# A change to a kernel

A Trainium2 kernel in Tile for eight cores. Each change is traced through the code before it is run; then its result is given, and at the end why.

## The inputs

From the reference program:

~~~python
kernel_name = 'mk_early_fusion_d1_tok_img256_r4_aef951'
~~~

The reference program's inputs, by name, type and shape, before any split over the cores:

~~~text
x: bfloat16 [4, 64, 56, 56]
txt: bfloat16 [4, 77, 64]
L0_tok_W1: bfloat16 [576, 64]
L0_tok_b1: bfloat16 [64]
L0_tok_W2: bfloat16 [64, 576]
L0_tok_b2: bfloat16 [576]
L0_tok_W3: bfloat16 [576, 64]
L0_tok_b3: bfloat16 [64]
L0_attn_W_Q: bfloat16 [64, 64]
L0_attn_W_V: bfloat16 [64, 64]
L0_attn_W_O: bfloat16 [64, 64]
L0_ffn_gate_w: bfloat16 [64, 8]
L0_ffn_gate_b: bfloat16 [8]
L0_ffn_W1: bfloat16 [8, 64, 128]
L0_ffn_b1: bfloat16 [8, 128]
L0_ffn_W2: bfloat16 [8, 128, 64]
L0_ffn_b2: bfloat16 [8, 64]
~~~

## The kernel

This version passes the check below. Parts that the changes do not touch are left out, as marked.

~~~python
import math
import numpy as np
import concourse.bass as bass
from concourse import mybir
# ... lines 5 to 10 stand in the diff
T = 3213
NI = 112
NT = 7
NP = NI + NT
NJ = 14
NC = NP * NJ
BOUNDS = [0, 401, 803, 1204, 1606, 2007, 2409, 2810, 3212, 3213]
W57 = 57
NS_SYNC = 7
# ... lines 20 to 25 left out
C_BB = C_BS + NJ
C_B2 = C_BB + NJ
C_HM = C_B2 + NJ
C_END = C_HM + 2
H_TRIG, H_PM, H_IV = 0, 1792, 1792 + 126
H_TRI = H_IV + 19 * NJ
H_END = H_TRI + 128
def input_shard_spec():
    b = ("core_a", "core_b")
    return {"x": (b, None, None, None), "txt": (b, None, None)}
# ... lines 36 to 43 left out
def _tables():
    cols = []
    for lev in range(3):
        bc = 2**lev
        bs = T // bc
        hf = bs // 2
# ... lines 50 to 58 left out
    st = np.array(BOUNDS[:-1])
    en = np.array(BOUNDS[1:])
    g9 = np.arange(9)
    pf, ph = [], []
    for half in range(2):
# ... lines 64 to 84 left out
        rsv = np.zeros((19, NJ, 9))
# ... lines 86 to 121 left out
    hm = np.stack([f[:, C_HM : C_HM + 2] for f in pf])
    return dict(
        pf=np.stack(pf).astype(np.float32),
        ph=np.stack(ph).astype(np.float16),
        hm=hm.astype(np.float32),
        eye=np.eye(128, dtype=np.float32),
    )
def _ns_schedule():
    l, cs = 2e-9, []
    for it in range(17):
# ... lines 132 to 138 left out
        cs.append((a, c))
    return cs
def kernel(tc, ins, outs):
    nc = tc.nc
    out = outs[0]
    tb = {k: nc.inline_tensor(v, name="c_" + k) for k, v in _tables().items()}
    pid = nc.partition_id()
    half = pid % 2
    with (
        tc.tile_pool(name="cst", bufs=1) as cst,
        tc.tile_pool(name="wk", bufs=1) as wk,
        tc.tile_pool(name="ch", bufs=2) as ch,
        tc.tile_pool(name="ps2", bufs=3, space=bass.MemoryType.PSUM) as ps2,
        tc.tile_pool(name="ps1", bufs=2, space=bass.MemoryType.PSUM) as ps1,
    ):
        def pbig(name):
            return ps2.tile([128, 2, 512], F32, name=name, tag="big")
        def pone(name, dt=F32):
            return ps1.tile([128, 512 if dt == F32 else 1024], dt, name=name, tag="one")
        V, G_, S_ = nc.vector, nc.gpsimd, nc.scalar
        mm = nc.tensor.matmul
        x = ins["x"]
# ... lines 161 to 167 stand in the diff
        halo = cst.tile([128, 1, 56], BF16, name="halo")
        for hp in range(2):
            nc.gpsimd.dma_start(out=halo[64 * hp : 64 * hp + 64], in_=x[0, :, bass.ds(28 - half, 1), :])
        hm = cst.tile([128, 2], F32, name="hm")
        nc.gpsimd.dma_start(out=hm[:], in_=tb["hm"][bass.ds(half, 1), :, :].rearrange("a p c -> (a p) c"))
        def load_pairs(eng, dst, src):
            s = src.rearrange("(c k) o -> c (k o)", k=9)
            eng.dma_start(out=dst[0:64].rearrange("p k o -> p (k o)"), in_=s)
            eng.dma_start(out=dst[64:128, 0:8].rearrange("p k o -> p (k o)"), in_=s[:, 64:576])
        w1s = cst.tile([128, 9, 64], BF16, name="w1s")
        load_pairs(nc.scalar, w1s, ins["L0_tok_W1"][:, :])
        w2 = cst.tile([64, 576], BF16, name="w2")
        nc.sync.dma_start(out=w2[:], in_=ins["L0_tok_W2"][:, :])
        b1 = cst.tile([64, 1], BF16, name="b1")
        nc.sync.dma_start(out=b1[:], in_=ins["L0_tok_b1"][:].rearrange("(c o) -> c o", o=1))
        b2r = cst.tile([128, 9], BF16, name="b2r")
        b2v = ins["L0_tok_b2"][:].rearrange("(c k) -> c k", k=9)
# ... lines 185 to 191 stand in the diff
        nc.sync.dma_start(out=txt[:], in_=ins["txt"][0, :, :])
        wv = cst.tile([64, 64], BF16, name="wv")
        nc.sync.dma_start(out=wv[:], in_=ins["L0_attn_W_V"][:, :])
        wo = cst.tile([64, 64], BF16, name="wo")
# ... lines 196 to 201 stand in the diff
        idb = cst.tile([128, 128], BF16, name="idb")
        V.tensor_copy(idb[:], idf[:])
        idh = cst.tile([128, 128], F16, name="idh")
        V.tensor_copy(idh[:], idf[:])
        id2 = cst.tile([64, 2, 64], F32, name="id2")
        G_.tensor_copy(id2[:], idf[0:64, 0:64].unsqueeze(1).to_broadcast([64, 2, 64]))
        NB = 1 + 31 * W57
        dbuf = cst.tile([128, NB], BF16, name="dbuf")
        ebuf = cst.tile([128, NB], BF16, name="ebuf")
# ... lines 211 to 213 left out
        G_.memset(ebuf[:, 0 : 29 * W57].rearrange("p (r c) -> p r c", c=W57)[:, :, 0:3], 0.0)
# ... lines 215 to 217 left out
        G_.tensor_copy(b2s[0:64], b2r[0:64])
        G_.tensor_copy(b2s[64:128, 0:8], b2r[64:128, 0:8])
        b3f = cst.tile([64, 1], F32, name="b3f")
        G_.tensor_copy(b3f[:], b3[:])
        def rows(buf, p0, r0, n, s):
# ... lines 223 to 233 stand in the diff
        CH = 7 * W57
        hT = cst.tile([64, NC + 2], F16, name="hT")
        hTj = hT[:, 0:NC].rearrange("p (j t) -> p j t", t=NP)
        def tok_h1(pr):
            n0 = pr * 2 * CH
            h1p = pbig("h1p")
            for cc in range(2):
                for m, (buf, off, K, tap) in enumerate(pairs):
                    o = off + n0 + cc * CH
                    mm(h1p[0:64, cc, 0:CH], lhsT=w1s[0:K, tap, :], rhs=buf[0:K, o : o + CH], start=(m == 0), stop=(m == 4))
            h1 = ch.tile([64, 2, CH], F16, name="h1")
            V.tensor_scalar(out=h1[:], in0=h1p[0:64, :, 0:CH], scalar1=b1f[:], scalar2=0.0, op0=ALU.add, op1=ALU.max)
            return h1
        def tok_rest(pr, h1):
            n0 = pr * 2 * CH
            hp = pbig("hp")
            def w3(m, ts):
                K, tap = pairs[m][2:]
                for cc in range(2):
                    mm(hp[0:64, cc, 0:CH], lhsT=w3s[0:K, tap, :], rhs=ts[0:K, cc * CH : (cc + 1) * CH], start=(m == 0), stop=(m == 4))
            prev = None
            for m, (buf, off, K, tap) in enumerate(pairs):
                sp = pbig("sp")
                for cc in range(2):
                    mm(sp[0:K, cc, 0:CH], lhsT=w2p[:, tap : tap + K // 64, :].rearrange("p k c -> p (k c)"), rhs=h1[:, cc, :], start=True, stop=True)
                if prev:
                    w3(*prev)
                s = ch.tile([128, 2 * CH], F16, name="s")
                S_.activation(out=s[0:K].rearrange("p (a c) -> p a c", a=2), in_=sp[0:K, :, 0:CH], func=ACT.Sigmoid, bias=b2s[0:K, tap : tap + 1])
                ts = ch.tile([128, 2 * CH], F16, name="ts")
                V.tensor_tensor(out=ts[0:K], in0=s[0:K], in1=buf[0:K, off + n0 : off + n0 + 2 * CH], op=ALU.mult)
                prev = (m, ts)
            w3(*prev)
            for cc in range(2):
                q = (pr * 2 + cc) * 28
                S_.activation(
                    out=hTj[:, :, q : q + 28].rearrange("p j (r u) -> p r u j", u=4),
                    in_=hp[0:64, cc, 0:CH].rearrange("p (r c) -> p r c", c=W57)[:, :, :56].rearrange("p r (u j) -> p r u j", j=NJ),
# ... lines 272 to 279 stand in the diff
        mm(m0[0:64, 0:64], lhsT=wq[:], rhs=wq[:], start=True, stop=True)
        rs_ = wk.tile([64, 1], F32, name="rs_")
        V.tensor_reduce(out=rs_[:], in_=m0[0:64, 0:64], axis=AX.X, op=ALU.add, apply_absolute_value=True)
        nc.tensor.transpose(m0[0:1, 64:128], rs_[:], idf[0:64, 0:64])
        r1 = wk.tile([1, 2], F32, name="r1")
        V.tensor_reduce(out=r1[:, 0:1], in_=m0[0:1, 64:128], axis=AX.X, op=ALU.max)
        V.reciprocal(r1[:, 1:2], r1[:, 0:1])
        ones1 = cst.tile([1, 128], F32, name="ones1")
        G_.memset(ones1[:], 1.0)
        mm(m0[0:64, 128:129], lhsT=ones1[:, 0:64], rhs=r1[:, 1:2], start=True, stop=True)
        alpha = wk.tile([64, 1], F32, name="alpha")
        V.tensor_copy(alpha[:], m0[0:64, 128:129])
        X = wk.tile([64, 64], F32, name="X", tag="X", bufs=2)
        V.tensor_scalar(out=X[:], in0=tA[0:64, 0:64], scalar1=alpha[:], scalar2=None, op0=ALU.mult)
# ... lines 294 to 306 stand in the diff
            NT_ = N[:, 0, :] if sym else N[:, 1, :]
# ... lines 308 to 315 stand in the diff
                V.scalar_tensor_tensor(out=Tt[:, 0:w], in0=N[:, 0:w], scalar=float(-c2 * a), in1=caI[:, 0:w], op0=ALU.mult, op1=ALU.add)
                n2 = pone("n2")
                mm(n2[0:64, 0:64], lhsT=NT_, rhs=N[:, 0, :], start=True, stop=True)
                if w == 2:
                    mm(n2[0:64, 64:128], lhsT=N[:, 0, :], rhs=NT_, start=True, stop=True)
                xp_ = n2
                xo = 128
            else:
                xp_ = pone("xp_")
                xo = 128
            if last:
                mm(xp_[0:64, xo : xo + 64], lhsT=X[:], rhs=NT_, start=True, stop=True)
            else:
                mm(xp_[0:64, xo : xo + 64], lhsT=NT_, rhs=X[:], start=True, stop=True)
            if it == NS_SYNC:
                mm(xp_[0:64, xo + 64 : xo + 128], lhsT=X[:], rhs=NT_, start=True, stop=True)
                XX = wk.tile([64, 2, 64], F32, name="XX")
                V.tensor_copy(XX[:].rearrange("p a c -> p (a c)"), xp_[0:64, xo : xo + 128])
                X = XX[:, 0, :]
                n2 = pone("n2")
                mm(n2[0:64, 0:64], lhsT=XX[:, 1, :], rhs=wqf[:], start=True, stop=True)
                mm(n2[0:64, 64:128], lhsT=wqf[:], rhs=XX[:, 1, :], start=True, stop=True)
                N = wk.tile([64, 2, 64], F32, name="N", tag="N", bufs=2)
                V.scalar_tensor_tensor(out=N[:].rearrange("p a c -> p (a c)"), in0=n2[0:64, 0:128], scalar=float(-c2), in1=caI[:].rearrange("p a c -> p (a c)"), op0=ALU.mult, op1=ALU.add)
                continue
            if not last:
                N = wk.tile([64, 2, 64], F32, name="N", tag="N", bufs=2)
                V.scalar_tensor_tensor(
                    out=N[:, 0:w].rearrange("p a c -> p (a c)"), in0=n2[0:64, 0 : 64 * w], scalar=float(c2 / c),
                    in1=Tt[:, 0:w].rearrange("p a c -> p (a c)"), op0=ALU.mult, op1=ALU.add,
                )
# ... lines 347 to 354 stand in the diff
        nc.gpsimd.dma_start(out=pf[:], in_=tb["pf"][bass.ds(half, 1), :, :].rearrange("a p c -> (a p) c"))
        fw1 = cst.tile([65, 8, 128], BF16, name="fw1")
        nc.gpsimd.dma_start(out=fw1[0:64], in_=ins["L0_ffn_W1"][:, :, :].rearrange("e d h -> d e h"))
        nc.gpsimd.dma_start(out=fw1[64:65], in_=ins["L0_ffn_b1"][:, :].rearrange("(o e) h -> o e h", o=1))
        fw2 = cst.tile([128, 8, 64], BF16, name="fw2")
        nc.gpsimd.dma_start(out=fw2[:], in_=ins["L0_ffn_W2"][:, :, :].rearrange("e h d -> h e d"))
        gw = cst.tile([65, 8], BF16, name="gw")
        nc.gpsimd.dma_start(out=gw[0:64], in_=ins["L0_ffn_gate_w"][:, :])
        nc.gpsimd.dma_start(out=gw[64:65], in_=ins["L0_ffn_gate_b"][:].rearrange("(o e) -> o e", o=1))
        fb2 = cst.tile([8, 64], BF16, name="fb2")
        nc.gpsimd.dma_start(out=fb2[:], in_=ins["L0_ffn_b2"][:, :])
        trig = ph[0:NP, 0:1792].rearrange("p (a j c) -> p a j c", a=2, c=64)
        opm = ph[0:NP, H_PM:H_IV].rearrange("p (j g) -> p j g", g=9)
        iv = ph[0:NP, H_IV:H_TRI].rearrange("p (j g) -> p j g", g=19)
# ... lines 369 to 453 stand in the diff
        stp = pone("stp")
        for jj in range(7):
            mm(stp[0:NP, 2 * NJ + jj : 3 * NJ : 7], lhsT=sqh[:, jj * NP : jj * NP + NP], rhs=o64[:], start=True, stop=True, skip_group_check=True)
        sqf = sqq[:].rearrange("p a c -> p (a c)")
# ... lines 458 to 497 stand in the diff
                mm(sgq[0:9, a * 128 : a * 128 + 128], lhsT=wi[:, j, a, :], rhs=rt[:, j, a].rearrange("p b c -> p (b c)"), start=(j == 0), stop=(j == NJ - 1))
        sgs = wk.tile([9, 2, 2, 64], F32, name="sgs")
        V.tensor_copy(sgs[:].rearrange("p a b c -> p (a b c)"), sgq[0:9, 0:256])
        V.tensor_tensor(out=payload[0:9, 0:128].rearrange("p (a c) -> p a c", a=2), in0=sgs[:, :, 0, :], in1=sgs[:, :, 1, :], op=ALU.add)
        slots = wk.tile([19, 8, 193], F32, name="slots")
        groups = [list(range(8))]
        with tc.collective(replica_groups=groups, shared_outs=[slots[:]], sems=1) as cc:
            (recv,) = cc.sems
            cc.remote_dma_broadcast_einops(slots[:], payload[:], remote_sem=recv, repeat="R p f -> S p R f")
            cc.wait_inc(recv, 16, acquire=[slots[:]])
        A = wk.tile([NP, NJ, 10], F32, name="A")
        dq = wk.tile([NP, NJ, 64], F32, name="dq")
        G_.tensor_tensor(out=dq[:], in0=qk[:, :, 0, :], in1=qk[:, :, 1, :], op=ALU.mult)
        dd = wk.tile([NP, NJ], F32, name="dd")
        V.tensor_reduce(out=dd[:], in_=dq[:], axis=AX.X, op=ALU.add)
        V.tensor_tensor(out=dd[:], in0=dd[:], in1=rqk[:, :, 0], op=ALU.mult)
        V.tensor_tensor(out=A[:, :, 9], in0=dd[:], in1=rqk[:, :, 1], op=ALU.mult)
        rps = pone("rps")
        for j in range(NJ):
            mm(rps[0:NP, 0:130].rearrange("p (a c) -> p a c", a=2), lhsT=tri, rhs=v[:, j, :].unsqueeze(1).to_broadcast([NP, 2, 65]), start=(j == 0), stop=False, skip_group_check=True)
        for j in range(7):
            mm(rps[0:NP, 65:130], lhsT=idh[0:NP, 0:NP], rhs=v[:, j, :], start=False, stop=(j == 6), skip_group_check=True)
        rsb = wk.tile([NP, 2, 65], F16, name="rsb")
        S_.copy(out=rsb[:].rearrange("p a c -> p (a c)"), in_=rps[0:NP, 0:130])
# ... lines 522 to 531 left out
        G_.tensor_scalar(out=o16[:], in0=pf[0:126, C_O126 : C_O126 + NP], scalar1=16.0, scalar2=None, op0=ALU.mult)
        tots = wk.tile([19, 193], F32, name="tots")
        pmv = slots[:].rearrange("p (b h) f -> p b h f", h=2)[:, bass.ds(pid // 2, 1)]
        V.tensor_tensor(out=tots[:].unsqueeze(1), in0=pmv[:, :, 0, :], in1=pmv[:, :, 1, :], op=ALU.add)
# ... lines 536 to 541 left out
        S_.copy(out=kT[:], in_=ftp[0:64, 16:25])
# ... lines 543 to 545 left out
        V.tensor_tensor(out=fbd[:], in0=fr[0:126, 0:9].unsqueeze(1).to_broadcast([126, NJ, 9]), in1=pf[0:126, C_B1 : C_B1 + NJ].unsqueeze(2).to_broadcast([126, NJ, 9]), op=ALU.mult)
        ft = pone("ft")
        mm(ft[0:NP, 0:126], lhsT=pf[0:126, C_O126 : C_O126 + NP], rhs=fbd[:].rearrange("p j g -> p (j g)"), start=True, stop=True)
        V.tensor_scalar(out=A[:, :, 0:9], in0=ft[0:NP, 0:126].rearrange("p (j g) -> p j g", g=9), scalar1=8.0, scalar2=None, op0=ALU.mult)
        sbp = pone("sbp")
        mm(sbp[0:126, 0:65], lhsT=pf[0:19, C_RSV : C_RSV + 126], rhs=tots[:, 128:193], start=True, stop=True)
        mm(sbp[0:126, 65:130], lhsT=pf[0:19, C_RB : C_RB + 126], rhs=tots[:, 128:193], start=True, stop=True)
        sbs = wk.tile([126, 2, 65], F32, name="sbs")
        S_.copy(out=sbs[:].rearrange("p a c -> p (a c)"), in_=sbp[0:126, 0:130])
        bdm = wk.tile([126, 2, NJ, 65], F16, name="bdm")
        for k, cc_ in ((1, C_BB), (0, C_BS)):
            G_.tensor_tensor(
                out=bdm[:, k], in0=sbs[:, k, :].unsqueeze(1).to_broadcast([126, NJ, 65]),
                in1=pf[0:126, cc_ : cc_ + NJ].unsqueeze(2).to_broadcast([126, NJ, 65]), op=ALU.mult,
            )
        for a in range(2):
            mm(Pp[0:NP, a, 0:455], lhsT=o16[:], rhs=bdm[:, 1, a * 7 : a * 7 + 7, :].rearrange("p j c -> p (j c)"), start=False, stop=True, skip_group_check=True)
        def bc10(t):
            return t.unsqueeze(2).to_broadcast([NP, NJ, 10])
# ... lines 565 to 567 left out
        dev = wk.tile([NP, NJ, 10], F32, name="dev")
        var = wk.tile([NP, NJ], F32, name="var")
        mx = wk.tile([NP, NJ], F32, name="mx")
        am = wk.tile([NP, NJ, 10], F32, name="am")
        V.tensor_tensor(out=w10[:], in0=A[:], in1=cn, op=ALU.mult)
        V.tensor_reduce(out=mean[:], in_=w10[:], axis=AX.X, op=ALU.add)
        V.tensor_tensor(out=dev[:], in0=A[:], in1=bc10(mean[:]), op=ALU.subtract)
        V.tensor_tensor(out=w10[:], in0=dev[:], in1=cn, op=ALU.mult)
# ... lines 576 to 592 stand in the diff
        V.reciprocal(Z[:], Z[:])
        V.tensor_tensor(out=Z[:], in0=Z[:], in1=pf[0:NP, C_IN : C_IN + NJ], op=ALU.mult)
        V.tensor_tensor(out=dev[:], in0=dev[:], in1=bc10(Z[:]), op=ALU.mult)
        D = wk.tile([NP, NJ, 9], F16, name="D")
        G_.memset(D[:], 0.0)
        V.tensor_tensor(out=D[:, :, 0:8], in0=dev[:, :, 0:8], in1=pfc(C_MF, 8), op=ALU.mult)
        pcw = wk.tile([NP, NJ, 9], F32, name="pcw")
        V.tensor_tensor(out=pcw[:], in0=dev[:, :, 0:9], in1=pfc(C_OH, 9), op=ALU.mult)
        pc = wk.tile([NP, NJ], F32, name="pc")
        V.tensor_reduce(out=pc[:], in_=pcw[:], axis=AX.X, op=ALU.add)
        dT = pone("dT", F16)
        nc.tensor.transpose(dT[0:126, 0:NP], D[:].rearrange("p j g -> p (j g)"), idh[0:NP, 0:NP])
        dTs = wk.tile([126, NP], F16, name="dTs")
        S_.copy(out=dTs[:], in_=dT[0:126, 0:NP])
        t1 = wk.tile([NP, NJ, 65], F16, name="t1")
        t2 = wk.tile([NP, NJ, 65], F16, name="t2")
        G_.tensor_tensor(out=t2[:], in0=v[:], in1=dev[:, :, 9:10].to_broadcast([NP, NJ, 65]), op=ALU.mult)
        x2 = wk.tile([NP, NJ, 64], F16, name="x2")
        sq = wk.tile([NP, NJ, 64], BF16, name="sq")
        s2 = wk.tile([NP, 2, NJ], F32, name="s2")
        r16 = wk.tile([NP, NJ], F16, name="r16")
        x2h = wk.tile([NP, NJ, 64], F16, name="x2h")
        x2T = wk.tile([65, NC], F16, name="x2T")
        G_.memset(x2T[64:65, :], 1.0)
        for a in range(2):
            js = slice(a * 7, a * 7 + 7)
            V.tensor_tensor(
                out=t1[:, js], in0=Pp[0:NP, a, 0:455].rearrange("p (j c) -> p j c", c=65),
                in1=pc[:, js].unsqueeze(2).to_broadcast([NP, 7, 65]), op=ALU.mult,
            )
        for a in range(2):
            js = slice(a * 7, a * 7 + 7)
            mm(yp[0:NP, a, 0:455], lhsT=dTs[:], rhs=bdm[:, 0, js, :].rearrange("p j c -> p (j c)"), start=False, stop=False, skip_group_check=True)
            mm(yp[0:NP, a, 0:455], lhsT=idh[0:NP, 0:NP], rhs=t1[:, js].rearrange("p j c -> p (j c)"), start=False, stop=False, skip_group_check=True)
            mm(yp[0:NP, a, 0:455], lhsT=idh[0:NP, 0:NP], rhs=t2[:, js].rearrange("p j c -> p (j c)"), start=False, stop=True, skip_group_check=True)
        def yv(a):
            return yp[0:NP, a, 0:455].rearrange("p (j c) -> p j c", c=65)
        for a in range(2):
            js = slice(a * 7, a * 7 + 7)
            m7 = wk.tile([NP, 7], F32, name="m7", bufs=2)
            V.tensor_copy(m7[:], yv(a)[:, :, 64])
# ... lines 634 to 641 stand in the diff
            xp = pone("xp", F16)
# ... lines 643 to 648 stand in the diff
        def bc8(t):
            return t.unsqueeze(2).to_broadcast([NP, NJ, 8])
        g0 = wk.tile([NP, NJ, 8], F32, name="g0")
        lgv = lg[0:NP, 0:112].rearrange("p (j e) -> p j e", e=8)
        gm = wk.tile([NP, NJ], F32, name="gm")
        V.tensor_reduce(out=gm[:], in_=lgv, axis=AX.X, op=ALU.max)
        V.tensor_tensor(out=g0[:], in0=lgv, in1=bc8(gm[:]), op=ALU.subtract)
# ... lines 656 to 662 stand in the diff
        V.tensor_tensor(out=g1[:], in0=g0[:], in1=bc8(gm[:]), op=ALU.is_ge)
        ge = wk.tile([NP, NJ, 8], F32, name="ge")
        V.tensor_scalar(out=ge[:], in0=th[:], scalar1=-1.0, scalar2=1.0, op0=ALU.mult, op1=ALU.add)
        V.reciprocal(ge[:], ge[:])
        V.scalar_tensor_tensor(out=ge[:], in0=th[:], scalar=1.0, in1=ge[:], op0=ALU.add, op1=ALU.mult)
        gz = wk.tile([NP, NJ], F32, name="gz")
        V.tensor_reduce(out=gz[:], in_=ge[:], axis=AX.X, op=ALU.add)
        V.reciprocal(gz[:], gz[:])
        V.tensor_tensor(out=g1[:], in0=g1[:], in1=ge[:], op=ALU.mult)
        cw = wk.tile([NP, NJ, 8], F32, name="cw")
        V.tensor_tensor(out=cw[:], in0=g1[:], in1=bc8(gz[:]), op=ALU.mult)
        cwh = wk.tile([NP, NJ, 8], F16, name="cwh")
        G_.tensor_copy(cwh[:], cw[:])
        cwTp = pone("cwTp", F16)
# ... lines 677 to 702 stand in the diff
            dst = yv(a)[:, jo : jo + nj, 0:64]
# ... lines 704 to 735 stand in the diff
~~~

## The check

Each version is built for the chip and then run in the instruction-level simulator with its race detector on. The run must end, and the outputs must be finite and agree with the reference within bounds. A version can fail by a data race, a semaphore race, a deadlock, NaN or inf, wrong values, a read of memory that it has not written, or a refusal by the build. The simulator fills memory that was never written with NaN and refuses most reads of bytes that still belong to an earlier tile. Tile gives a tile its slot at its first write; tiles of one tag take their slots in the order in which the code first writes them, while other ready work may be reordered; a deadlock over slots is found when the kernel is built.

## Change 1, to the kernel above

~~~diff
--- before.py
+++ after.py
@@ -5,6 +5,7 @@
 F32 = mybir.dt.float32
 F16 = mybir.dt.float16
 BF16 = mybir.dt.bfloat16
+I32 = mybir.dt.int32
 ACT = mybir.ActivationFunctionType
 ALU = mybir.AluOpType
 AX = mybir.AxisListType
@@ -161,7 +162,7 @@
         wq = cst.tile([64, 64], BF16, name="wq")
         nc.sync.dma_start(out=wq[:], in_=ins["L0_attn_W_Q"][:, :])
         idf = cst.tile([128, 128], F32, name="idf")
-        nc.gpsimd.dma_start(out=idf[:], in_=tb["eye"][:, :])
+        nc.sync.dma_start(out=idf[:], in_=tb["eye"][:, :])
         sm_x = cst.tile([128, 28, 56], BF16, name="sm_x")
         nc.scalar.dma_start(out=sm_x[0:64], in_=x[0, :, bass.ds(half * 28, 28), :])
         nc.sync.dma_start(out=sm_x[64:128], in_=x[0, :, bass.ds(half * 28, 28), :])
@@ -185,7 +186,7 @@
         nc.scalar.dma_start(out=b2r[0:64, :], in_=b2v)
         nc.sync.dma_start(out=b2r[64:128, 0:8], in_=b2v[:, 1:9])
         w3s = cst.tile([128, 9, 64], BF16, name="w3s")
-        load_pairs(nc.scalar, w3s, ins["L0_tok_W3"][:, :])
+        load_pairs(nc.sync, w3s, ins["L0_tok_W3"][:, :])
         b3 = cst.tile([64, 1], BF16, name="b3")
         nc.sync.dma_start(out=b3[:], in_=ins["L0_tok_b3"][:].rearrange("(c o) -> c o", o=1))
         txt = cst.tile([77, 64], BF16, name="txt")
@@ -196,6 +197,8 @@
         nc.sync.dma_start(out=wo[:], in_=ins["L0_attn_W_O"][:, :])
         warm = cst.tile([128, 512], BF16, name="warm")
         V.memset(warm[:], 0.0)
+        dum = cst.tile([128, 4], F32, name="dum")
+        S_.activation(out=dum[:, 0:1], in_=warm[:, 0:1], func=ACT.Sigmoid)
         wp = pone("wp")
         for _ in range(9):
             mm(wp[:], lhsT=warm[:, 0:128], rhs=warm[:], start=True, stop=True)
@@ -223,11 +226,11 @@
             a = 1 + r0 * W57 - s
             return buf[p0 : p0 + 64, a : a + n * W57].rearrange("p (r c) -> p r c", c=W57)[:, :, :56]
         V.tensor_copy(rows(dbuf, 0, 1, 28, 0), sm_x[0:64])
-        S_.copy(out=rows(ebuf, 0, 1, 28, 0), in_=sm_x[0:64])
+        V.tensor_copy(rows(ebuf, 0, 1, 28, 0), sm_x[0:64])
         V.tensor_copy(rows(dbuf, 64, 1, 28, 1), sm_x[64:128])
         V.tensor_copy(rows(ebuf, 64, 1, 28, 55), sm_x[64:128])
         for buf, p0, r, s, m in ((dbuf, 0, 0, 0, 0), (ebuf, 0, 0, 0, 0), (dbuf, 64, 0, 1, 0), (dbuf, 0, 29, 0, 1), (dbuf, 64, 29, 1, 1)):
-            G_.tensor_scalar(out=rows(buf, p0, r, 1, s), in0=halo[p0 : p0 + 64], scalar1=hm[p0 : p0 + 64, m : m + 1], scalar2=None, op0=ALU.mult)
+            V.tensor_scalar(out=rows(buf, p0, r, 1, s), in0=halo[p0 : p0 + 64], scalar1=hm[p0 : p0 + 64, m : m + 1], scalar2=None, op0=ALU.mult)
         pairs = [(dbuf, 0, 128, 0), (ebuf, 2, 128, 2), (dbuf, 58, 128, 4), (dbuf, 114, 128, 6), (dbuf, 116, 64, 8)]
         w2p = cst.tile([64, 9, 64], BF16, name="w2p")
         V.tensor_copy(w2p[:], w2[:].rearrange("p (c k) -> p k c", k=9))
@@ -272,8 +275,6 @@
                     func=ACT.Identity,
                     bias=b3f[:],
                 )
-        h1a = tok_h1(0)
-        h1b = tok_h1(1)
         tA = pone("tA", BF16)
         nc.tensor.transpose(tA[0:64, 0:64], wq[:], idb[0:64, 0:64])
         m0 = pone("m0")
@@ -294,13 +295,58 @@
         wqf = cst.tile([64, 64], F32, name="wqf")
         G_.tensor_copy(wqf[:], wq[:])
         cs = _ns_schedule()
-        caI = wk.tile([64, 2, 64], F32, name="caI", bufs=3)
+        cas = []
+        for i, (a, c) in enumerate(cs):
+            w = 1 if i <= NS_SYNC else 2
+            cas.append(wk.tile([64, w, 64], F32, name=f"caI{i}"))
+            G_.tensor_scalar(out=cas[i][:], in0=id2[:, 0:w], scalar1=float(c * a), scalar2=0.0, op0=ALU.mult, op1=ALU.add)
+        caI = cas[0]
         a, c = cs[0]
-        G_.tensor_scalar(out=caI[:], in0=id2[:], scalar1=float(c * a), scalar2=0.0, op0=ALU.mult, op1=ALU.add)
         N = wk.tile([64, 2, 64], F32, name="N", tag="N", bufs=2)
         nal = wk.tile([64, 1], F32, name="nal")
         V.tensor_scalar(out=nal[:], in0=alpha[:], scalar1=float(-c), scalar2=None, op0=ALU.mult)
         V.scalar_tensor_tensor(out=N[:, 0, :], in0=m0[0:64, 0:64], scalar=nal[:], in1=caI[:, 0, :], op0=ALU.mult, op1=ALU.add)
+        cen = cst.tile([64, 64], F32, name="cen")
+        G_.tensor_scalar(out=cen[:], in0=idf[0:64, 0:64], scalar1=1.0, scalar2=-1.0 / 64, op0=ALU.mult, op1=ALU.add)
+        cenh = cst.tile([64, 64], F16, name="cenh")
+        G_.tensor_copy(cenh[:], cen[:])
+        i65 = cst.tile([64, 65], F16, name="i65")
+        G_.memset(i65[:], 1.0 / 64)
+        G_.tensor_copy(i65[:, 0:64], idf[0:64, 0:64])
+        qkw = cst.tile([64, 128], BF16, name="qkw")
+        vw = cst.tile([64, 65], F16, name="vw")
+        woT_p = pone("woT_p", BF16)
+        nc.tensor.transpose(woT_p[0:64, 0:64], wo[:], idb[0:64, 0:64])
+        woT = cst.tile([64, 64], BF16, name="woT")
+        S_.copy(out=woT[:], in_=woT_p[0:64, 0:64])
+        mv_p = pone("mv_p")
+        mm(mv_p[0:64, 0:64], lhsT=wv[:], rhs=woT[:], start=True, stop=True)
+        mv = wk.tile([64, 65], F32, name="mv")
+        S_.copy(out=mv[:, 0:64], in_=mv_p[0:64, 0:64])
+        V.tensor_reduce(out=mv[:, 64:65], in_=mv[:, 0:64], axis=AX.X, op=ALU.add)
+        V.tensor_scalar(out=mv[:, 64:65], in0=mv[:, 64:65], scalar1=1.0 / 64, scalar2=None, op0=ALU.mult)
+        mvc = pone("mvc")
+        mm(mvc[0:64, 0:65], lhsT=cen[:], rhs=mv[:], start=True, stop=True)
+        mm(mvc[0:64, 128:192], lhsT=cen[:], rhs=wqf[:], start=True, stop=True)
+        S_.copy(out=vw[:], in_=mvc[0:64, 0:65])
+        S_.copy(out=qkw[:, 0:64], in_=mvc[0:64, 128:192])
+        tx = pone("tx", BF16)
+        nc.tensor.transpose(tx[0:64, 0:77], txt[:], idb[0:77, 0:77])
+        G_.memset(hTj[:, :, NI:NP], 0.0)
+        G_.memset(hT[:, NC : NC + 2], 0.0)
+        V.tensor_scalar(
+            out=hTj[:, 0:11, NI:NP],
+            in0=tx[0:64, 0:77].rearrange("p (t j) -> p j t", j=11),
+            scalar1=hm[0:64, 0:1], scalar2=None, op0=ALU.mult,
+        )
+        eps = cst.tile([128, 1], F32, name="eps")
+        G_.memset(eps[:], 1e-5)
+        blk = cst.tile([128, 2], BF16, name="blk")
+        G_.memset(blk[:], 0.0)
+        G_.memset(blk[0:64, 0:1], 1.0)
+        G_.memset(blk[64:128, 1:2], 1.0)
+        o64 = cst.tile([128, 2], BF16, name="o64")
+        G_.tensor_scalar(out=o64[:], in0=blk[:], scalar1=1.0 / 64, scalar2=0.0, op0=ALU.mult, op1=ALU.add)
         for it in range(17):
             a, c = cs[it]
             sym = it <= NS_SYNC
@@ -308,8 +354,7 @@
             last = it == 16
             if not last:
                 a2, c2 = cs[it + 1]
-                caI = wk.tile([64, 2, 64], F32, name="caI", bufs=3)
-                G_.tensor_scalar(out=caI[:], in0=id2[:], scalar1=float(c2 * a2), scalar2=0.0, op0=ALU.mult, op1=ALU.add)
+                caI = cas[it + 1]
             w = 1 if it + 1 <= NS_SYNC else 2
             if not last and it != NS_SYNC:
                 Tt = wk.tile([64, 2, 64], F32, name="Tt", bufs=2)
@@ -347,8 +392,9 @@
             X = wk.tile([64, 64], F32, name="X", tag="X", bufs=2)
             V.tensor_copy(X[:], xp_[0:64, xo : xo + 64])
         wkT = X
-        tok_rest(0, h1a)
-        tok_rest(1, h1b)
+        pk = pone("pk")
+        mm(pk[0:64, 0:64], lhsT=cen[:], rhs=wkT[:], start=True, stop=True)
+        S_.copy(out=qkw[:, 64:128], in_=pk[0:64, 0:64])
         ph = cst.tile([128, H_END], F16, name="ph")
         nc.gpsimd.dma_start(out=ph[:], in_=tb["ph"][bass.ds(half, 1), :, :].rearrange("a p c -> (a p) c"))
         pf = cst.tile([128, C_END], F32, name="pf")
@@ -369,85 +415,53 @@
         tri = ph[0:NP, H_TRI : H_TRI + NP]
         def pfc(c0, w):
             return pf[0:NP, c0 : c0 + NJ * w].rearrange("p (j g) -> p j g", g=w)
-        cen = cst.tile([64, 64], F32, name="cen")
-        G_.tensor_scalar(out=cen[:], in0=idf[0:64, 0:64], scalar1=1.0, scalar2=-1.0 / 64, op0=ALU.mult, op1=ALU.add)
-        cenh = cst.tile([64, 64], F16, name="cenh")
-        G_.tensor_copy(cenh[:], cen[:])
-        i65 = cst.tile([64, 65], F16, name="i65")
-        G_.memset(i65[:], 1.0 / 64)
-        G_.tensor_copy(i65[:, 0:64], idf[0:64, 0:64])
-        qkw = cst.tile([64, 128], BF16, name="qkw")
-        vw = cst.tile([64, 65], F16, name="vw")
-        woT_p = pone("woT_p", BF16)
-        nc.tensor.transpose(woT_p[0:64, 0:64], wo[:], idb[0:64, 0:64])
-        woT = cst.tile([64, 64], BF16, name="woT")
-        S_.copy(out=woT[:], in_=woT_p[0:64, 0:64])
-        mv_p = pone("mv_p")
-        mm(mv_p[0:64, 0:64], lhsT=wv[:], rhs=woT[:], start=True, stop=True)
-        mv = wk.tile([64, 65], F32, name="mv")
-        S_.copy(out=mv[:, 0:64], in_=mv_p[0:64, 0:64])
-        V.tensor_reduce(out=mv[:, 64:65], in_=mv[:, 0:64], axis=AX.X, op=ALU.add)
-        V.tensor_scalar(out=mv[:, 64:65], in0=mv[:, 64:65], scalar1=1.0 / 64, scalar2=None, op0=ALU.mult)
-        mvc = pone("mvc")
-        mm(mvc[0:64, 0:65], lhsT=cen[:], rhs=mv[:], start=True, stop=True)
-        mm(mvc[0:64, 128:192], lhsT=cen[:], rhs=wqf[:], start=True, stop=True)
-        S_.copy(out=vw[:], in_=mvc[0:64, 0:65])
-        S_.copy(out=qkw[:, 0:64], in_=mvc[0:64, 128:192])
-        pk = pone("pk")
-        mm(pk[0:64, 0:64], lhsT=cen[:], rhs=wkT[:], start=True, stop=True)
-        S_.copy(out=qkw[:, 64:128], in_=pk[0:64, 0:64])
-        rep8 = cst.tile([8, NJ, 8], BF16, name="rep8")
-        G_.tensor_copy(rep8[:], idb[0:8, 0:8].unsqueeze(1).to_broadcast([8, NJ, 8]))
-        b2p = pone("b2p")
-        mm(b2p[0:112, 0:64], lhsT=rep8[:].rearrange("p j e -> p (j e)"), rhs=fb2[:], start=True, stop=True)
-        b2sb = wk.tile([112, 64], F32, name="b2sb")
-        S_.copy(out=b2sb[:], in_=b2p[0:112, 0:64])
-        b2bd = cst.tile([112, NJ, 64], F16, name="b2bd")
-        G_.tensor_tensor(
-            out=b2bd[:],
-            in0=b2sb[:].unsqueeze(1).to_broadcast([112, NJ, 64]),
-            in1=pf[0:112, C_B2 : C_B2 + NJ].unsqueeze(2).to_broadcast([112, NJ, 64]),
-            op=ALU.mult,
-        )
-        tx = pone("tx", BF16)
-        nc.tensor.transpose(tx[0:64, 0:77], txt[:], idb[0:77, 0:77])
-        G_.memset(hTj[:, :, NI:NP], 0.0)
-        G_.memset(hT[:, NC : NC + 2], 0.0)
-        V.tensor_scalar(
-            out=hTj[:, 0:11, NI:NP],
-            in0=tx[0:64, 0:77].rearrange("p (t j) -> p j t", j=11),
-            scalar1=hm[0:64, 0:1], scalar2=None, op0=ALU.mult,
-        )
-        pw = cst.tile([128, 2], F32, name="pw")
-        G_.memset(pw[:, 0:1], 0.5)
-        G_.memset(pw[:, 1:2], -0.5)
-        blk = cst.tile([128, 2], BF16, name="blk")
-        G_.memset(blk[:], 0.0)
-        G_.memset(blk[0:64, 0:1], 1.0)
-        G_.memset(blk[64:128, 1:2], 1.0)
-        o64 = cst.tile([128, 2], BF16, name="o64")
-        G_.tensor_scalar(out=o64[:], in0=blk[:], scalar1=1.0 / 64, scalar2=0.0, op0=ALU.mult, op1=ALU.add)
+        h1a = tok_h1(0)
+        h1b = tok_h1(1)
+        tok_rest(0, h1a)
+        tok_rest(1, h1b)
+        def rsqrt(xin, shape, name):
+            y = wk.tile(shape, F32, name=name + "y")
+            t = wk.tile(shape, F32, name=name + "t")
+            yi = y[:].bitcast(I32)
+            V.tensor_scalar(out=yi, in0=xin.bitcast(I32), scalar1=1, scalar2=None, op0=ALU.logical_shift_right)
+            V.tensor_scalar(out=yi, in0=yi, scalar1=-1, scalar2=0x5F3759DF, op0=ALU.mult, op1=ALU.add)
+            for _ in range(2):
+                V.tensor_tensor(out=t[:], in0=y[:], in1=y[:], op=ALU.mult)
+                V.scalar_tensor_tensor(out=t[:], in0=t[:], scalar=-0.5, in1=xin, op0=ALU.mult, op1=ALU.mult)
+                V.scalar_tensor_tensor(out=y[:], in0=t[:], scalar=1.5, in1=y[:], op0=ALU.add, op1=ALU.mult)
+            return y
         HC = NC // 2
-        hcp = pbig("hcp")
-        for a in range(2):
-            for k, (c0, n) in enumerate(((0, 417), (417, 416))):
-                mm(hcp[64 * a : 64 * a + 64, k, 0:417], lhsT=cenh[:], rhs=hT[:, a * HC + c0 : a * HC + c0 + 417], start=True, stop=True)
+        qk = wk.tile([NP, NJ, 2, 64], BF16, name="qk")
+        rt = wk.tile([NP, NJ, 2, 2, 64], BF16, name="rt")
         sqh = wk.tile([128, 834], BF16, name="sqh")
-        S_.activation(out=sqh[:].rearrange("p (k c) -> p k c", k=2), in_=hcp[:, :, 0:417], func=ACT.Square)
         sqq = wk.tile([128, 4, 417], BF16, name="sqq")
-        for a in range(2):
+        def token_qk(a):
+            qq = pbig("qq")
+            for k, (ja, n) in enumerate(((a * 7, 4), (a * 7 + 4, 3))):
+                for jj in range(n):
+                    mm(qq[0:NP, k, jj * 128 : jj * 128 + 128], lhsT=hTj[:, ja + jj, :], rhs=qkw[:], start=True, stop=True, skip_group_check=True)
+                S_.copy(out=qk[:, ja : ja + n].rearrange("p j a c -> p (j a c)"), in_=qq[0:NP, k, 0 : n * 128])
+            js = slice(a * 7, a * 7 + 7)
+            def tb4(k, lo, n):
+                return trig[:, k, js, lo : lo + n].unsqueeze(2).to_broadcast([NP, 7, 2, n])
+            V.tensor_tensor(out=rt[:, js, :, 0, :], in0=qk[:, js], in1=tb4(0, 0, 64), op=ALU.mult)
+            V.tensor_tensor(out=rt[:, js, :, 1, 0:32], in0=qk[:, js, :, 32:64], in1=tb4(1, 0, 32), op=ALU.mult)
+            G_.tensor_tensor(out=rt[:, js, :, 1, 32:64], in0=qk[:, js, :, 0:32], in1=tb4(1, 32, 32), op=ALU.mult)
+        def squares(a):
             qp = pbig("qp")
             for k in range(2):
                 c0 = (2 * a + k) * 417
                 mm(qp[:, k, 0:417], lhsT=qkw[:], rhs=hT[:, c0 : c0 + 417], start=True, stop=True)
             S_.activation(out=sqq[:, 2 * a : 2 * a + 2, :], in_=qp[:, :, 0:417], func=ACT.Square)
-        qk = wk.tile([NP, NJ, 2, 64], BF16, name="qk")
-        for a, (j0, nj) in enumerate(((0, 4), (7, 4))):
-            qq = pbig("qq")
-            for k, (ja, n) in enumerate(((a * 7, 4), (a * 7 + 4, 3))):
-                for jj in range(n):
-                    mm(qq[0:NP, k, jj * 128 : jj * 128 + 128], lhsT=hTj[:, ja + jj, :], rhs=qkw[:], start=True, stop=True, skip_group_check=True)
-                S_.copy(out=qk[:, ja : ja + n].rearrange("p j a c -> p (j a c)"), in_=qq[0:NP, k, 0 : n * 128])
+        token_qk(0)
+        hcp = pbig("hcp")
+        for a in range(2):
+            for k, (c0, n) in enumerate(((0, 417), (417, 416))):
+                mm(hcp[64 * a : 64 * a + 64, k, 0:417], lhsT=cenh[:], rhs=hT[:, a * HC + c0 : a * HC + c0 + 417], start=True, stop=True)
+        S_.activation(out=sqh[:].rearrange("p (k c) -> p k c", k=2), in_=hcp[:, :, 0:417], func=ACT.Square)
+        squares(0)
+        squares(1)
+        token_qk(1)
         vp = pbig("vp")
         for j in range(NJ):
             mm(vp[0:NP, j // 7, (j % 7) * 65 : (j % 7) * 65 + 65], lhsT=hTj[:, j, :], rhs=vw[:], start=True, stop=True, skip_group_check=True)
@@ -458,40 +472,36 @@
         for j in range(NJ):
             mm(stp[0:NP, 2 * j : 2 * j + 2], lhsT=sqf[:, j * NP : j * NP + NP], rhs=blk[:], start=True, stop=True, skip_group_check=True)
         st = wk.tile([NP, 3 * NJ], F32, name="st")
-        V.tensor_copy(st[:, 0 : 2 * NJ], stp[0:NP, 0 : 2 * NJ])
+        V.tensor_scalar(out=st[:, 0 : 2 * NJ], in0=stp[0:NP, 0 : 2 * NJ], scalar1=1e-30, scalar2=None, op0=ALU.max)
         V.tensor_scalar(out=st[:, 2 * NJ :], in0=stp[0:NP, 2 * NJ : 3 * NJ], scalar1=1e-5, scalar2=None, op0=ALU.add)
-        G_.tensor_tensor(out=st[:], in0=st[:], in1=pw[0:NP, 0:1].to_broadcast([NP, 3 * NJ]), op=ALU.pow)
-        V.scalar_tensor_tensor(
-            out=st[:, 0 : 2 * NJ].rearrange("p (j a) -> p j a", a=2),
-            in0=st[:, 2 * NJ :].unsqueeze(2).to_broadcast([NP, NJ, 2]), scalar=1e-8,
-            in1=st[:, 0 : 2 * NJ].rearrange("p (j a) -> p j a", a=2), op0=ALU.mult, op1=ALU.add,
-        )
-        rr = wk.tile([NP, 3 * NJ], F32, name="rr")
-        V.reciprocal(rr[:], st[:])
-        rqk = rr[:, 0 : 2 * NJ].rearrange("p (j a) -> p j a", a=2)
-        rstd = rr[:, 2 * NJ :]
-        wi = wk.tile([NP, NJ, 2, 9], BF16, name="wi")
-        V.tensor_tensor(
-            out=wi[:], in0=opm.unsqueeze(2).to_broadcast([NP, NJ, 2, 9]),
-            in1=rqk.unsqueeze(3).to_broadcast([NP, NJ, 2, 9]), op=ALU.mult,
-        )
+        S_.activation(out=dum[0:NP, 1:2], in_=st[:, 0:1], func=ACT.Exp, scale=0.0)
+        r = rsqrt(st[:], [NP, 3 * NJ], "rst")
+        rstd = r[:, 2 * NJ :]
         v = wk.tile([NP, NJ, 65], F16, name="v")
         V.tensor_tensor(
             out=v[:].rearrange("p (a j) c -> p a j c", a=2), in0=vp[0:NP, :, 0:455].rearrange("p a (j c) -> p a j c", c=65),
             in1=rstd.unsqueeze(2).to_broadcast([NP, NJ, 65]).rearrange("p (a j) c -> p a j c", a=2), op=ALU.mult,
         )
-        rt = wk.tile([NP, NJ, 2, 2, 64], BF16, name="rt")
-        def tb4(k, lo, n):
-            return trig[:, k, :, lo : lo + n].unsqueeze(2).to_broadcast([NP, NJ, 2, n])
-        V.tensor_tensor(out=rt[:, :, :, 0, :], in0=qk[:], in1=tb4(0, 0, 64), op=ALU.mult)
-        V.tensor_tensor(out=rt[:, :, :, 1, 0:32], in0=qk[:, :, :, 32:64], in1=tb4(1, 0, 32), op=ALU.mult)
-        V.tensor_tensor(out=rt[:, :, :, 1, 32:64], in0=qk[:, :, :, 0:32], in1=tb4(1, 32, 32), op=ALU.mult)
+        nn = wk.tile([NP, 3 * NJ], F32, name="nn")
+        V.tensor_tensor(out=nn[:], in0=st[:], in1=r[:], op=ALU.mult)
+        n3 = wk.tile([NP, NJ, 2], F32, name="n3")
+        V.scalar_tensor_tensor(
+            out=n3[:], in0=nn[:, 2 * NJ :].unsqueeze(2).to_broadcast([NP, NJ, 2]), scalar=1e-8,
+            in1=nn[:, 0 : 2 * NJ].rearrange("p (j a) -> p j a", a=2), op0=ALU.mult, op1=ALU.add,
+        )
+        rqk = wk.tile([NP, NJ, 2], F32, name="rqk")
+        V.reciprocal(rqk[:], n3[:])
+        wi = wk.tile([NP, NJ, 2, 9], BF16, name="wi")
+        V.tensor_tensor(
+            out=wi[:], in0=opm.unsqueeze(2).to_broadcast([NP, NJ, 2, 9]),
+            in1=rqk[:].unsqueeze(3).to_broadcast([NP, NJ, 2, 9]), op=ALU.mult,
+        )
         payload = wk.tile([19, 193], F32, name="payload")
         G_.memset(payload[:, 0:128], 0.0)
         sg = pone("sg")
         for j in range(NJ):
             mm(sg[0:19, 0:65], lhsT=iv[:, j, :], rhs=v[:, j, :], start=(j == 0), stop=(j == NJ - 1))
-        V.tensor_copy(payload[:, 128:193], sg[0:19, 0:65])
+        S_.copy(out=payload[:, 128:193], in_=sg[0:19, 0:65])
         sgq = pone("sgq")
         for a in range(2):
             for j in range(NJ):
@@ -576,17 +586,13 @@
         V.tensor_tensor(out=w10[:], in0=w10[:], in1=dev[:], op=ALU.mult)
         V.tensor_reduce(out=var[:], in_=w10[:], axis=AX.X, op=ALU.add)
         V.tensor_tensor(out=var[:], in0=var[:], in1=pf[0:NP, C_EP : C_EP + NJ], op=ALU.max)
-        G_.tensor_tensor(out=var[:], in0=var[:], in1=pw[0:NP, 1:2].to_broadcast([NP, NJ]), op=ALU.pow)
+        rs = rsqrt(var[:], [NP, NJ], "rsv")
         V.tensor_tensor(out=am[:], in0=A[:], in1=pfc(C_MK, 10), op=ALU.add)
         V.tensor_reduce(out=mx[:], in_=am[:], axis=AX.X, op=ALU.max)
         V.tensor_tensor(out=am[:], in0=am[:], in1=bc10(mx[:]), op=ALU.subtract)
-        V.tensor_tensor(out=am[:], in0=am[:], in1=bc10(var[:]), op=ALU.mult)
-        sg_ = wk.tile([NP, NJ, 10], F32, name="sg_")
-        S_.activation(out=sg_[:], in_=am[:], func=ACT.Sigmoid)
-        om = wk.tile([NP, NJ, 10], F32, name="om")
-        V.tensor_scalar(out=om[:], in0=sg_[:], scalar1=-1.0, scalar2=1.0, op0=ALU.mult, op1=ALU.add)
-        V.reciprocal(om[:], om[:])
-        V.tensor_tensor(out=dev[:], in0=om[:], in1=sg_[:], op=ALU.mult)
+        V.tensor_tensor(out=am[:], in0=am[:], in1=bc10(rs[:]), op=ALU.mult)
+        S_.activation(out=dev[:], in_=am[:], func=ACT.Exp)
+        S_.activation(out=dum[0:NP, 2:3], in_=dev[:, 0, 0:1], func=ACT.Sqrt)
         V.tensor_tensor(out=w10[:], in0=dev[:], in1=cn, op=ALU.mult)
         Z = wk.tile([NP, NJ], F32, name="Z")
         V.tensor_reduce(out=Z[:], in_=w10[:], axis=AX.X, op=ALU.add)
@@ -634,8 +640,10 @@
             V.tensor_tensor(out=x2[:, js], in0=yv(a)[:, :, 0:64], in1=m7[:].unsqueeze(2).to_broadcast([NP, 7, 64]), op=ALU.subtract)
             S_.activation(out=sq[:, js], in_=x2[:, js], func=ACT.Square, scale=0.125)
             V.tensor_reduce(out=s2[:, 0, js], in_=sq[:, js], axis=AX.X, op=ALU.add)
-            G_.tensor_scalar(out=s2[:, 1, js], in0=s2[:, 0, js], scalar1=1e-5, scalar2=None, op0=ALU.add)
-            G_.tensor_tensor(out=r16[:, js], in0=s2[:, 1, js], in1=pw[0:NP, 1:2].to_broadcast([NP, 7]), op=ALU.pow)
+        S_.activation(out=s2[:, 1, :], in_=s2[:, 0, :], func=ACT.Sqrt, bias=eps[0:NP])
+        S_.activation(out=dum[0:NP, 3:4], in_=s2[:, 1, 0:1], func=ACT.Gelu)
+        V.reciprocal(s2[:, 0, :], s2[:, 1, :])
+        V.tensor_copy(r16[:], s2[:, 0, :])
         for a in range(2):
             js = slice(a * 7, a * 7 + 7)
             V.tensor_tensor(out=x2h[:, js], in0=x2[:, js], in1=r16[:, js].unsqueeze(2).to_broadcast([NP, 7, 64]), op=ALU.mult)
@@ -643,6 +651,19 @@
             for jj in range(7):
                 nc.tensor.transpose(xp[0:64, jj * 120 : jj * 120 + NP], x2h[:, a * 7 + jj, :], idh[0:NP, 0:NP])
             S_.copy(out=x2T[0:64, a * 833 : a * 833 + 833].rearrange("p (j t) -> p j t", t=NP), in_=xp[0:64, 0:840].rearrange("p (j t) -> p j t", t=120)[:, :, 0:NP])
+        rep8 = cst.tile([8, NJ, 8], BF16, name="rep8")
+        G_.tensor_copy(rep8[:], idb[0:8, 0:8].unsqueeze(1).to_broadcast([8, NJ, 8]))
+        b2p = pone("b2p")
+        mm(b2p[0:112, 0:64], lhsT=rep8[:].rearrange("p j e -> p (j e)"), rhs=fb2[:], start=True, stop=True)
+        b2sb = wk.tile([112, 64], F32, name="b2sb")
+        S_.copy(out=b2sb[:], in_=b2p[0:112, 0:64])
+        b2bd = cst.tile([112, NJ, 64], F16, name="b2bd")
+        G_.tensor_tensor(
+            out=b2bd[:],
+            in0=b2sb[:].unsqueeze(1).to_broadcast([112, NJ, 64]),
+            in1=pf[0:112, C_B2 : C_B2 + NJ].unsqueeze(2).to_broadcast([112, NJ, 64]),
+            op=ALU.mult,
+        )
         lg = pone("lg")
         for j in range(NJ):
             mm(lg[0:NP, j * 8 : j * 8 + 8], lhsT=x2T[:, j * NP : j * NP + NP], rhs=gw[:], start=True, stop=True, skip_group_check=True)
@@ -656,7 +677,6 @@
         th = wk.tile([NP, NJ, 8], F32, name="th")
         S_.activation(out=th[:], in_=g0[:], func=ACT.Tanh, scale=0.5)
         g1 = wk.tile([NP, NJ, 8], F32, name="g1")
-        V.scalar_tensor_tensor(out=g1[:], in0=g0[:], scalar=0.0, in1=g0[:], op0=ALU.is_ge, op1=ALU.add)
         V.tensor_scalar(out=g1[:], in0=g0[:], scalar1=0.0, scalar2=-1e30, op0=ALU.is_ge, op1=ALU.mult)
         V.tensor_tensor(out=g1[:], in0=g1[:], in1=g0[:], op=ALU.add)
         V.tensor_reduce(out=gm[:], in_=g1[:], axis=AX.X, op=ALU.max)
@@ -677,26 +697,24 @@
         nc.tensor.transpose(cwTp[0:112, 0:NP], cwh[:].rearrange("p j e -> p (j e)"), idh[0:NP, 0:NP])
         cwT = wk.tile([112, NP], F16, name="cwT")
         V.tensor_copy(cwT[:], cwTp[0:112, 0:NP])
-        grp = [(0, 4), (4, 3), (7, 4), (11, 3)]
+        grp = [(0, 4), (4, 3), (7, 3), (10, 4)]
         GT = [wk.tile([128, 8, nj * NP], F16, name=f"G{i}") for i, (_, nj) in enumerate(grp)]
-        osb = wk.tile([NP, 2, 448], BF16, name="osb")
+        osb = wk.tile([NP, NJ, 64], BF16, name="osb")
         sy = wk.tile([NP, NJ, 8, 64], F16, name="sy")
-        def ffn1(gi):
+        def up_gelu(gi, e2):
             j0, nj = grp[gi]
             n = nj * NP
-            for e2 in range(4):
-                up = pbig("up")
-                for k in range(2):
-                    mm(up[:, k, 0:n], lhsT=fw1[:, 2 * e2 + k, :], rhs=x2T[:, j0 * NP : j0 * NP + n], start=True, stop=True)
-                S_.activation(out=GT[gi][:, 2 * e2 : 2 * e2 + 2, :], in_=up[:, :, 0:n], func=ACT.Gelu)
-        def ffn2(gi):
-            j0, nj = grp[gi]
-            for jj in range(nj):
-                j = j0 + jj
-                yy = pone("yy")
-                for e in range(8):
-                    mm(yy[0:NP, e * 64 : e * 64 + 64], lhsT=GT[gi][:, e, jj * NP : (jj + 1) * NP], rhs=fw2[:, e, :], start=True, stop=True, skip_group_check=True)
-                V.tensor_tensor(out=sy[:, j], in0=yy[0:NP].rearrange("p (e c) -> p e c", c=64), in1=cw[:, j, :].unsqueeze(2).to_broadcast([NP, 8, 64]), op=ALU.mult)
+            up = pbig("up")
+            for k in range(2):
+                mm(up[:, k, 0:n], lhsT=fw1[:, 2 * e2 + k, :], rhs=x2T[:, j0 * NP : j0 * NP + n], start=True, stop=True)
+            S_.activation(out=GT[gi][:, 2 * e2 : 2 * e2 + 2, :], in_=up[:, :, 0:n], func=ACT.Gelu)
+        def down(j):
+            gi = max(i for i in range(4) if grp[i][0] <= j)
+            jj = j - grp[gi][0]
+            yy = pone("yy")
+            for e in range(8):
+                mm(yy[0:NP, e * 64 : e * 64 + 64], lhsT=GT[gi][:, e, jj * NP : (jj + 1) * NP], rhs=fw2[:, e, :], start=True, stop=True, skip_group_check=True)
+            V.tensor_tensor(out=sy[:, j], in0=yy[0:NP].rearrange("p (e c) -> p e c", c=64), in1=cw[:, j, :].unsqueeze(2).to_broadcast([NP, 8, 64]), op=ALU.mult)
         def red(gi):
             j0, nj = grp[gi]
             a, jo = j0 // 7, j0 % 7
@@ -704,32 +722,41 @@
             mm(dst, lhsT=cwT[:], rhs=b2bd[:, j0 : j0 + nj, :], start=False, stop=False, skip_group_check=True)
             for e in range(8):
                 mm(dst, lhsT=idh[0:NP, 0:NP], rhs=sy[:, j0 : j0 + nj, e, :], start=False, stop=(e == 7), skip_group_check=True)
-        every = wk.tile([NP, 2, 8, 448], BF16, name="every")
-        def send(a):
-            V.tensor_copy(osb[:, a, :].rearrange("p (j c) -> p j c", c=64), yv(a)[:, :, 0:64])
-            with tc.collective(replica_groups=groups, shared_outs=[every[:, a]], sems=1) as cc:
+            V.tensor_copy(osb[:, j0 : j0 + nj], dst)
+        def send(i, j0, j1):
+            n = (j1 - j0) * 64
+            every = wk.tile([NP, 8, n], BF16, name=f"every{i}")
+            src = osb[:, j0:j1].rearrange("p j c -> p (j c)")
+            with tc.collective(replica_groups=groups, shared_outs=[every[:]], sems=1) as cc:
                 (recv,) = cc.sems
-                cc.remote_dma_broadcast_einops(every[:, a], osb[:, a], remote_sem=recv, repeat="R p f -> S p R f")
-                cc.wait_inc(recv, 16, acquire=[every[:, a]])
-            ev = every[:, a].rearrange("p (b h) f -> p b h f", h=2)
+                cc.remote_dma_broadcast_einops(every[:], src, remote_sem=recv, repeat="R p f -> S p R f")
+                cc.wait_inc(recv, 16, acquire=[every[:]])
+            ev = every[:].rearrange("p (b h) f -> p b h f", h=2)
             for hf in range(2):
                 o = out[:, 1568 * hf : 1568 * hf + 1568, :].rearrange("b (p j) c -> p b (j c)", j=NJ)
-                eng = nc.sync if hf else nc.scalar
-                eng.dma_start(out=o[:, :, a * 448 : a * 448 + 448], in_=ev[0:NI, :, hf, :])
+                eng = nc.sync if hf or i == 0 else nc.scalar
+                eng.dma_start(out=o[:, :, j0 * 64 : j1 * 64], in_=ev[0:NI, :, hf, :])
             o = out[:, 3136:3213, :].rearrange("b (p j) c -> p b (j c)", j=11)
-            n = 448 if a == 0 else 256
-            nc.sync.dma_start(out=o[:, :, a * 448 : a * 448 + n], in_=ev[NI:NP, :, 1, 0:n])
-        ffn1(0)
-        ffn1(1)
-        ffn2(0)
-        ffn1(2)
+            n = (min(j1, 11) - j0) * 64
+            nc.gpsimd.dma_start(out=o[:, :, j0 * 64 : j0 * 64 + n], in_=ev[NI:NP, :, 1, 0:n])
+        for e2 in range(4):
+            up_gelu(0, e2)
+        for e2 in range(4):
+            up_gelu(1, e2)
+            down(e2)
         red(0)
-        ffn2(1)
+        for e2 in range(3):
+            up_gelu(2, e2)
+            down(4 + e2)
         red(1)
-        send(0)
-        ffn1(3)
-        ffn2(2)
+        up_gelu(2, 3)
+        for e2 in range(3):
+            up_gelu(3, e2)
+            down(7 + e2)
         red(2)
-        ffn2(3)
+        up_gelu(3, 3)
+        send(0, 0, 10)
+        for j in range(10, 14):
+            down(j)
         red(3)
-        send(1)
+        send(1, 10, 14)
~~~

### Trace

1. Hunks in order.
   - `I32` is added. `idf` and `w3s` loads move to the sync queue.
   - `dum` [128,4] F32 is new, with a Sigmoid write.
   - The `ebuf` copy and halo scaling move to Vector.
   - The `tok_h1` calls move behind the Newton–Schulz loop, the `tok_rest` calls further down.
   - `caI` (3 buffers) becomes 17 tiles in `cas`.
   - The `cen`, `i65`, `vw`, `qkw`, `tx`, `blk` and `o64` block moves ahead of the loop. `eps` is new; `pw` goes.
   - `rsqrt` is new. The q/k, square and rope work is split into `token_qk` and `squares`.
   - `st`, `nn`, `n3`, `rqk` are reworked; the `sg` copy moves to Scalar.
   - Sigmoid/(1-sigmoid) becomes Exp. The x2 norm uses Sqrt and reciprocal.
   - `rep8`/`b2p`/`b2bd` move to just before `lg`. A dead `g1` write goes.
   - Groups become 4,3,3,4; the FFN is interleaved; `send` uses tokens 0–10 and 10–14, with separate `every{i}` tiles.

2. Loads. `idf` is F32 and `tb["eye"]` is float32, so no cast is requested. The Trainium skill's DMA page ties casts to the software path, so a sync load of equal dtypes is legal. `w3s` already used a hardware queue from Scalar.

3. Halo on Vector: `halo[p0 : p0 + 64]`, `hm[p0 : p0 + 64, ...]` and the output all start at p0 = 0 or 64, with one tensor input plus a pointer scalar in the same quadrant. The border memsets touch some of the same elements of these tiles, and Tile orders the accesses that overlap.

4. `cas` widths. i = 0..7 give w = 1, i = 8..16 give w = 2.
   - `it`=0 takes `cas[1]` with w = 1.
   - `it`=6 takes `cas[7]`, w = 1.
   - `it`=7 takes `cas[8]`; its branch flattens `caI[:]` against `n2[0:64, 0:128]`, needing width 2, which `cas[8]` has.
   - `it`=15 takes `cas[16]`, w = 2; `it`=16 skips.
   - Do 17 tiles share a slot? Each has its own name `caI{i}`, as the `G{i}` list does. Bytes: 8×256 + 9×512 = 6656 against 1536, a growth of 5 KiB. `every` stays 8×(640+256)×2 = 14336. No tight total is in sight.
   - `a, c = cs[0]` is reassigned after the list loop, so `nal` gets the right c.

5. PSUM "one" slots before the loop: `wp`, `tA`, `m0`, `woT_p`, `mv_p`, `mvc`, `tx`, then `n2`/`xp_`. Can two held slots block? `tA`'s last read is X's scaling by `alpha`, which needs only `m0`; `m0`'s last read is N. Each later tile is emptied by a Scalar or Vector op needing only earlier tiles or loads. `tx` waits on `hm` and on the Gpsimd memsets of `hTj`; the Gpsimd ops ahead depend on `id2`, `idf`, `wq`, `b1`, `b2r`, `b3` and `cen`. No cycle.

6. Moved reads. `mvc` needs `wqf` and `cen`, both written above it. `pk` follows `wkT = X`. `qkw[:, 64:128]` is filled from `pk` before `token_qk`. `hT` columns NI:NP and NC:NC+2 are memset earlier, while `tok_rest` fills 0..NI. `squares(1)` reads up to 1251+417 = 1668 = NC+2, covered. `trig` is sliced from `ph`, loaded above.

7. `token_qk` shapes. a=0: token starts 0 and 4, counts 4 and 3; a=1: 7 and 11. PSUM use is 4×128 = 512 floats, one bank. `rt[:, js, :, 0, :]` is [119,7,2,64] and `tb4(0,0,64)` matches. The Gpsimd product reads `qk` and `trig`, both SBUF, which is legal. "big" order is `qq`, `hcp`, `qp`, `qp`, `qq`, `vp`, three slots; `vp` waits for `rstd`, which needs `stp` from the other pool. Closed.

8. `rsqrt` arithmetic. Is the integer trick valid on an fp32 engine? The Trainium skill's Vector operand page says logical shifts are exact in raw-bit mode, while ordinary integer arithmetic is fp32, inexact past 2^24.
   - The shift is a separate instruction with a lone `logical_shift_right`, so its bits are exact.
   - The second, `mult` -1 and `add` 0x5F3759DF, rounds values near 1.6e9 to about 64–128 units. In a mantissa of 2^23 that is about 1e-5 of the seed, far under its 3.4% error.
   - The result is positive and below 2^31. Two Newton steps: 3.4e-2, then 1.8e-3, then about 5e-6. Enough for BF16/F16 consumers.

9. Range in `rsqrt`. `st` is floored at 1e-30: y about 1e15, y² about 1e30, x·y² about 1, finite. For a zero token `nn` is 1e-15, and `n3` adds 3.2e-3×1e-8 = 3.2e-11, so `rqk` is about 3e10, as before. `var` is floored by the `C_EP` column, whose values are left out; the old power -0.5 required them positive too. `st` is kept unmodified, so `nn = st*r` is the square root. `rqk[:, :, 0]` indexes a tile where an AP stood; its shape [119,14] agrees.

10. Exp. sigmoid/(1-sigmoid) equals exp, and `am` is at most 0 after the maximum is subtracted, so `dev` lies in [0,1]. The `dum` Sqrt reads a nonnegative value; the Exp on `st` with scale 0 gives 1; nothing reads `dum`.

11. x2 norm. Both halves of `s2[:, 0]` are reduced before one Sqrt with `bias=eps[0:NP]`, [119,1], memset 1e-5. The reciprocal overwrites `s2[:, 0]` after the Sqrt read it; Tile orders this. `r16` peaks near 316, within F16.

12. `b2p` comes after both `xp` tiles and before `lg`; `S_.copy` empties it, needing only `fb2` and `rep8`. `b2bd` is written before `red(0)` reads it.

13. FFN order. `down(0..3)` runs after all of `up_gelu(0,*)`; `down(4..6)` reads G1, finished by `up_gelu(1,3)`; `down(7..9)` follows `up_gelu(2,3)`; `down(10..13)` follows `up_gelu(3,3)`. Group lookup: j=9 gives gi=2, jj=2; j=10 gives gi=3, jj=0. Group 3 streams 4×119 = 476 columns, under 512.

14. `red`. Group 2: a=1, jo=0, 3 tokens; group 3: jo=3, tokens 3..6 of bank a=1. Does the `osb` copy collide with later matmuls into the same bank? Copy and matmuls both access `yp`, and Tile serialises same-bank accesses of two engines. `start=False` keeps bits set, so sums continue onto the earlier y in disjoint columns.

15. `send(0)` reads `osb[:, 0:10]`, complete after `red(2)`; `send(1)` reads 10:14 after `red(3)`. `every0` is [119,8,640], `every1` [119,8,256], each its own `shared_outs` and receive semaphore, so the second broadcast cannot land in the first's bytes. Text output: 640 columns then (11-10)×64 = 64, ending at 704 = 11×64. Image output ends at 896. All output slices are disjoint. The Gpsimd store is a plain copy.

16. Weighing. No fault was met. The riskiest new access is the bitcast write of `y` followed by fp32 reads; `yi = y[:].bitcast(I32)` covers exactly y's bytes and both integer ops fill it before Newton reads. The remaining doubt is whether the builder accepts the integer immediates, plus the lines left out that might name `pw`. The forecast is a pass.

Verdict before the run: it passes the check (chance of passing: 83 in 100).

### Result

The version passed the check.

## Why change 1 passed

A near version produced NaN or inf:

~~~text
concourse.bass_interp.WorkerFailure: Worker process crashed during simulation: 1 (exit code 1), 2 (exit code 1), 3 (exit code 1), 4 (exit code 1), 5 (exit code 1), 6 (exit code 1), 7 (exit code 1), 8 (exit code 1)
Worker 1 raised bass_rust.NonfiniteError: rstt_670 has 196 nonfinite elements, 3.9215686274509802%
(The other workers' errors are in this exception's `raised`, and on stderr.)
~~~

From that version to this one:

~~~diff
--- before.py
+++ after.py
@@ -473,5 +473,5 @@
             mm(stp[0:NP, 2 * j : 2 * j + 2], lhsT=sqf[:, j * NP : j * NP + NP], rhs=blk[:], start=True, stop=True, skip_group_check=True)
         st = wk.tile([NP, 3 * NJ], F32, name="st")
-        V.tensor_copy(st[:, 0 : 2 * NJ], stp[0:NP, 0 : 2 * NJ])
+        V.tensor_scalar(out=st[:, 0 : 2 * NJ], in0=stp[0:NP, 0 : 2 * NJ], scalar1=1e-30, scalar2=None, op0=ALU.max)
         V.tensor_scalar(out=st[:, 2 * NJ :], in0=stp[0:NP, 2 * NJ : 3 * NJ], scalar1=1e-5, scalar2=None, op0=ALU.add)
         S_.activation(out=dum[0:NP, 1:2], in_=st[:, 0:1], func=ACT.Exp, scale=0.0)
~~~

The change drops the `pow` on Gpsimd and takes the root as `st*r` with a bit-trick `rsqrt`. The weak place is a token whose q and k are all zero. `hTj[:, :, NI:NP]` is memset to 0.0 and then filled only where `hm` is nonzero and only for j below 11, so the squares summed into `stp[0:NP, 0 : 2 * NJ]` are exactly zero there.

With x = 0 the shift gives 0, the seed is about the bit pattern 0x5F3759DF, near 1.3e19, and y*y is near 1.7e38, still finite. As -0.5 times it times 0 is zero, the first step multiplies y by 1.5. Then y is near 2e19, and y*y near 4e38 exceeds the fp32 maximum of 3.4e38: inf in `t`.

The near version, which differs only in `V.tensor_copy(st[:, 0 : 2 * NJ], ...)`, stopped on exactly that tile, `rstt_670`, with 196 nonfinite elements, 3.92% of 119 × 42 = 4998. 196 is 7 × 28, whole rows of the q/k columns, as seven zero text partitions would give (likely the cores with `hm` zero). This version's `scalar1=1e-30 ... op0=ALU.max` keeps x positive: y stays near 1e15, y*y near 1e30, and `nn` near 1e-15. The rule is fp32 overflow; the place comes from the message.

On a chip. No chip run of this version is shown, and a pass in the simulator leaves that open.

The trace in hindsight. The forecast was right. Step 9 decided it: it found the 1e-30 floor, the zero token and the finite y², which the near run confirms. The count in step 4 holds: 8×256 + 9×512 = 6656 bytes against 1536 is a growth of 5120 bytes, which is 5 KiB, and `every` stays at 14336. Step 16 names "the bitcast write of `y`" as the riskiest new access, while the line that the near run shows to be decisive is the floor on `st`. Step 9 rested on the left-out `C_EP` values, and step 16 on unseen lines for `pw`. The pass settles the integer immediates and those lines for the builder and simulator.

To carry over. When a root is replaced by a bit-trick reciprocal root with Newton steps, run it by hand at an input of exactly zero, such as padded tokens, and look for a floor that keeps y*y below the fp32 maximum.
